# Feed-forward pipeline: folding of the squared hidden tiles, and a new order of the per-unit steps on Pool, PE, ACT and DVE

A Trainium2 kernel in raw Bass, reviewed for correctness before it was run.

## The reference

~~~python
import numpy as np
import jax
import jax.numpy as jnp
def _softmax(x, axis=-1):
    return jax.nn.softmax(x, axis=axis)
def _gelu(x):
    return jax.nn.gelu(x, approximate=True)
def _silu(x):
    return jax.nn.silu(x)
def _sigmoid(x):
    return jax.nn.sigmoid(x)
def _layernorm(x, axis=-1, eps=1e-05):
    m = jnp.mean(x, axis=axis, keepdims=True)
    v = jnp.var(x, axis=axis, keepdims=True)
    return (x - m) / jnp.sqrt(v + eps)
def _scatter_add(tgt, idx, src, axis=0):
    return tgt.at[idx].add(src)
def _segment_sum(src, seg, n):
    return jax.ops.segment_sum(src, seg, n)
kernel_name = 'mk_sandwich_d1_jaxref_r8_1482c4'
def setup_inputs(seed: int=0):
    np.random.seed(seed)
    _w = jnp.asarray
    def _L0_attn_setup():
        import jax, jax.numpy as jnp
        import numpy as np
        B, N, E = (2, 256, 256)
        H, D = (16, 128)
        BASE = 10000.0
        def rope(t, offset=0):
            d = t.shape[-1]
            pos = jnp.arange(t.shape[1], dtype=jnp.float32) + offset
            inv = BASE ** (-jnp.arange(0, d, 2, dtype=jnp.float32) / d)
            ang = pos[:, None] * inv[None, :]
            cos = jnp.cos(ang)[None, :, None, :]
            sin = jnp.sin(ang)[None, :, None, :]
            t1, t2 = (t[..., :d // 2], t[..., d // 2:])
            return jnp.concatenate([t1 * cos - t2 * sin, t2 * cos + t1 * sin], axis=-1)
        key = jax.random.key(seed)
        ks = jax.random.split(key, 6)
        s = lambda k, shape, fan: jax.random.normal(k, shape, jnp.float32) / np.sqrt(fan)
        return {'x': jax.random.normal(ks[0], (B, N, E), jnp.float32), 'Wq': s(ks[1], (H * D, E), E), 'Wkv': s(ks[2], (2 * D, E), E), 'Wkvh': s(ks[3], (2 * H, E), E), 'Wg': s(ks[4], (2 * H, E), E), 'Wout': s(ks[5], (E, H * D), H * D)}
    _L0_attn_in = _L0_attn_setup()
    def _L0_ffn_setup():
        import jax, jax.numpy as jnp
        import numpy as np
        GROUP_SIZE = 64
        def ternary_quant(w_fp32, g=GROUP_SIZE):
            w = w_fp32.astype(jnp.bfloat16)
            w_g = w.reshape(-1, g)
            scale = jnp.clip(jnp.mean(jnp.abs(w_g), axis=-1, keepdims=True), 1e-08, None)
            q = jnp.clip(jnp.round(w_g / scale), -1, 1)
            w_hat = (q * scale).reshape(w.shape)
            return w + jax.lax.stop_gradient(w_hat - w)
        def rms_norm(x):
            eps = jnp.finfo(x.dtype).eps.astype(jnp.float32)
            xf = x.astype(jnp.float32)
            inv = jax.lax.rsqrt(jnp.mean(xf * xf, axis=-1, keepdims=True) + eps)
            return (xf * inv).astype(x.dtype)
        key = jax.random.key(seed)
        k1, k2, k3 = jax.random.split(key, 3)
        B, S, D = (2, 256, 256)
        H = 4 * D
        x = jax.random.normal(k1, (B, S, D), dtype=jnp.float32).astype(jnp.bfloat16)
        w_gate_up = jax.random.normal(k2, (2 * H, D), dtype=jnp.float32) * 0.02
        w_proj = jax.random.normal(k3, (D, H), dtype=jnp.float32) * 0.02
        return {'x': x, 'w_gate_up': w_gate_up, 'w_proj': w_proj}
    _L0_ffn_in = _L0_ffn_setup()
    _d = {'L0_attn_x': _L0_attn_in['x'], 'L0_attn_Wq': _L0_attn_in['Wq'], 'L0_attn_Wkv': _L0_attn_in['Wkv'], 'L0_attn_Wkvh': _L0_attn_in['Wkvh'], 'L0_attn_Wg': _L0_attn_in['Wg'], 'L0_attn_Wout': _L0_attn_in['Wout'], 'L0_ffn_w_gate_up': _L0_ffn_in['w_gate_up'], 'L0_ffn_w_proj': _L0_ffn_in['w_proj']}
    _x0 = _d['L0_attn_x']
    _d['L0_attn_x'] = jax.random.normal(jax.random.fold_in(jax.random.key(seed), 1), (16, 256, 256), dtype=_x0.dtype)
    del _x0
    return _d
def reference(L0_attn_x, L0_attn_Wq, L0_attn_Wkv, L0_attn_Wkvh, L0_attn_Wg, L0_attn_Wout, L0_ffn_w_gate_up, L0_ffn_w_proj):
    def _L0_attn_ref(x, Wq, Wkv, Wkvh, Wg, Wout):
        import jax, jax.numpy as jnp
        import numpy as np
        B, N, E = (2, 256, 256)
        H, D = (16, 128)
        BASE = 10000.0
        def rope(t, offset=0):
            d = t.shape[-1]
            pos = jnp.arange(t.shape[1], dtype=jnp.float32) + offset
            inv = BASE ** (-jnp.arange(0, d, 2, dtype=jnp.float32) / d)
            ang = pos[:, None] * inv[None, :]
            cos = jnp.cos(ang)[None, :, None, :]
            sin = jnp.sin(ang)[None, :, None, :]
            t1, t2 = (t[..., :d // 2], t[..., d // 2:])
            return jnp.concatenate([t1 * cos - t2 * sin, t2 * cos + t1 * sin], axis=-1)
        b, n, _ = x.shape
        q = (x @ Wq.T).reshape(b, n, H, D)
        kv = x @ Wkv.T
        kv_head = x @ Wkvh.T
        g = x @ Wg.T
        log_f = jnp.concatenate([jnp.zeros((b, 1, 2 * H), jnp.float32), jax.nn.log_sigmoid(g)], axis=1)
        log_f_cumsum = jnp.cumsum(log_f, axis=1)[:, :-1]
        kv_head = kv_head * jnp.exp(log_f_cumsum)
        kv_head = jnp.cumsum(kv_head, axis=1)
        kp, vp = (kv[..., :D], kv[..., D:])
        kh, vh = (kv_head[..., :H], kv_head[..., H:])
        k = jnp.einsum('bnd,bnh->bnhd', kp, kh)
        v = jnp.einsum('bnd,bnh->bnhd', vp, vh)
        q = rope(q)
        k = rope(k)
        scale = 1.0 / np.sqrt(D)
        scores = jnp.einsum('bnhd,bmhd->bhnm', q, k) * scale
        mask = jnp.tril(jnp.ones((n, n), bool))
        scores = jnp.where(mask[None, None], scores, -jnp.inf)
        p = jax.nn.softmax(scores, axis=-1)
        o = jnp.einsum('bhnm,bmhd->bnhd', p, v).reshape(b, n, H * D)
        return o @ Wout.T
    def _L0_ffn_ref(x, w_gate_up, w_proj):
        import jax, jax.numpy as jnp
        import numpy as np
        GROUP_SIZE = 64
        def ternary_quant(w_fp32, g=GROUP_SIZE):
            w = w_fp32.astype(jnp.bfloat16)
            w_g = w.reshape(-1, g)
            scale = jnp.clip(jnp.mean(jnp.abs(w_g), axis=-1, keepdims=True), 1e-08, None)
            q = jnp.clip(jnp.round(w_g / scale), -1, 1)
            w_hat = (q * scale).reshape(w.shape)
            return w + jax.lax.stop_gradient(w_hat - w)
        def rms_norm(x):
            eps = jnp.finfo(x.dtype).eps.astype(jnp.float32)
            xf = x.astype(jnp.float32)
            inv = jax.lax.rsqrt(jnp.mean(xf * xf, axis=-1, keepdims=True) + eps)
            return (xf * inv).astype(x.dtype)
        wq_gu = ternary_quant(w_gate_up)
        gu = jnp.einsum('bsd,hd->bsh', x, wq_gu)
        gate, up = jnp.split(gu, 2, axis=-1)
        h = jax.nn.silu(gate) * up
        hn = rms_norm(h)
        wq_p = ternary_quant(w_proj)
        return jnp.einsum('bsh,dh->bsd', hn, wq_p)
    x = L0_attn_x
    x = x + _layernorm(_L0_attn_ref(_layernorm(x, axis=-1), L0_attn_Wq, L0_attn_Wkv, L0_attn_Wkvh, L0_attn_Wg, L0_attn_Wout), axis=-1)
    x = x + _layernorm(_L0_ffn_ref(_layernorm(x, axis=-1), L0_ffn_w_gate_up, L0_ffn_w_proj), axis=-1)
    return x
_drawn_inputs = setup_inputs
def setup_inputs(seed=0):
    import zlib
    import numpy as np
    out = dict(_drawn_inputs(seed))
    spreads = {}
    factors = {}
    for name, (base, spread) in spreads.items():
        noise = np.random.default_rng([zlib.crc32(name.encode()), seed]).standard_normal(out[name].shape)
        drawn = base * np.exp(spread * noise) if base else spread * noise
        out[name] = jnp.asarray(drawn.astype(out[name].dtype))
    for name, factor in factors.items():
        out[name] = (out[name] * factor).astype(out[name].dtype)
    return out
~~~

## The kernel before

This version passed the check below.

Parts that the change does not touch are left out, as marked.

~~~python
from contextlib import ExitStack
import numpy as np
import concourse.bass as bass
from concourse import mybir
F32 = mybir.dt.float32
F32R = mybir.dt.float32r
BF16 = mybir.dt.bfloat16
ACT = mybir.ActivationFunctionType
ALU = mybir.AluOpType
AX = mybir.AxisListType
P = 128
BATCH, N, E = 16, 256, 256
H, D = 16, 128
FF = 4 * E
GROUP = 64
LN_EPS = 1e-5
RMS_EPS = float(np.finfo(np.float32).eps)
ROPE_BASE = 10000.0
NT = N // P
ET = E // P
TILES = BATCH * NT
HP = 2
PAIRS = H // HP
STEPS = BATCH * PAIRS
FT = FF // P
MASKED = -1e30
ARENA = 15360
LAG = dict(project=0, cos=0, swap=0, key=0, rope=1, score=1, softmax=2, turn=3, value=4, out=5)
DRAIN = LAG["out"] + 3
VH_STEP = 1
FRONT = dict(turn=0, split=0, split_lo=1, keys=1, gates=2, gates_one=2, key_swap=2, key_cos=3, key_sin=3, key_rope=4,
             decay_a=3, decay_b=4, coef=5, weigh=5, sum=6, store=6, values=5, values_hi=6, values_lo=6, vh=7)
AHEAD = dict(stats_a=3, stats_b=4, invert=5, bias=6, norm_a=6, norm_b=7)
FIRST = dict(stats_a=0, stats_b=0, invert=0, bias=1, norm_a=1, norm_b=1, turn=2, split=2, split_lo=3, keys=3, gates=4,
             gates_one=4, key_swap=4, key_cos=5, key_sin=5, key_rope=6, decay_a=5, decay_b=5, coef=5, weigh=5, sum_late=5,
             store=6, values=5, values_hi=6, values_lo=6, vh=7)
TAIL = dict(copy=5, stats=7, invert=7, bias=8, norm_a=11, norm_b=12, add=14)
TAIL_LAST = dict(copy=5, stats=6, invert=6, bias=7, norm_a=7, norm_b=7, add=7)
FLAG = dict(stats=0, norm=1, turn=1, up=2, sum=3, down=3, z=3, out=4)
FDRAIN = FLAG["out"]
FLEAD = 8
FSTART = PAIRS + 1
FC = 2
WSTEP = dict(cast=1, sum=2, scale=3, above=8, below=10, decide=15, sign=16, change=16, finish=17, turn=23, copy=23,
             store_chunk=23, next_load=13)
CHUNKS = 6
ROUND = 2 * PAIRS
ROWS_STEP = 1
KH_LEAD = 2
PLACE_DVE = {PAIRS - 6: 0, PAIRS - 4: 1, PAIRS - 2: 2, PAIRS: 3}
PLACE_POOL = {PAIRS: 4, PAIRS + 1: 5}
def sandwich_kernel(nc, x, wq, wkv, wkvh, wg, wout, wgu, wproj, rope, out):
    ctx = ExitStack()
    with ctx:
        def sb(name, shape, dt=F32):
            return ctx.enter_context(nc.sbuf_tensor(name, shape, dt))
        def sem(name):
            return ctx.enter_context(nc.semaphore(name))
        X = sb("X", [P, TILES, E])
# ... lines 60 to 106 left out
        T = [carve(HP, 3 * P) for _ in range(2)]
# ... lines 108 to 129 left out
        QF = 4
# ... lines 131 to 147 left out
        used[0] = T_at
        sig = [carve(FC * N) for _ in range(2)]
        zn = [carve(NT, E) for _ in range(2)]
        assert used[0] <= front_at_word
        used[0] = front_at_word
        squares = [carve(FT, N)]
        used[0] = w_stage_at
        squares.append(carve(FT, N))
        res = [spare[:, i * NT * E:(i + 1) * NT * E].rearrange("p (t e) -> p t e", e=E) for i in range(2)]
        x2_hi, x2_lo = xt_hi, xt_lo
# ... lines 158 to 179 left out
        rows_dram = nc.dram_tensor("w_rows", [CHUNKS + 1, P, FF], F32, kind="Internal").ap()
        tern_dram = nc.dram_tensor("w_tern_t", [CHUNKS, P, FF // 2], F32, kind="Internal").ap()
        kh_dram = nc.dram_tensor("kh_rows", [BATCH, H, N], F32, kind="Internal").ap()
        psum = ctx.enter_context(nc.psum_tensor("psum", [P, 8, 512], F32))
        bank = [psum[:, i, :] for i in range(8)]
        Q_BANK, O_BANK, Y_BANK, F_BANK = bank[0], bank[5], bank[6], bank[7]
        S_BANK, PT_BANK = bank[1:3], bank[3:5]
        Z_BANK = [bank[4], bank[6]]
        heads = lambda ap, n: ap.rearrange("p (h n) -> p h n", n=n)
        consts = sem("consts")
        zeroed = sem("zeroed")
        tables_in = sem("tables_in")
        x_first, x_second, x_half, x_rest = (sem(f"x_{k}") for k in ("first", "second", "half", "rest"))
        w_in = {k: sem(f"w_in_{k}") for k in ("q0", "q1", "kv", "hg", "o")}
        w_turned, w_hi_done, w_lo_done = sem("w_turned"), sem("w_hi_done"), sem("w_lo_done")
        ln1_stats, ln1_aggr, ln1_eps, ln1_inv, ln1_biased, ln1_done = (
            sem(f"ln1_{k}") for k in ("stats", "aggr", "eps", "inv", "biased", "done"))
        xt_turned, xt_hi_done, xt_lo_done = sem("xt_turned"), sem("xt_hi_done"), sem("xt_lo_done")
        kg_ready, k_swapped, k_cos_done, k_sin_done, k_ready = (
            sem(k) for k in ("kg_ready", "k_swapped", "k_cos_done", "k_sin_done", "k_ready"))
        gate_exp, gate_one, decay_done, coef_done, kvw_done, cum_done = (
            sem(k) for k in ("gate_exp", "gate_one", "decay_done", "coef_done", "kvw_done", "cum_done"))
        v_ready, v_hi_done, v_lo_done, vh_turned, vh_copied = (
            sem(k) for k in ("v_ready", "v_hi_done", "v_lo_done", "vh_turned", "vh_copied"))
        kh_stored, kh_spread = sem("kh_stored"), sem("kh_spread")
        y_copied, ln2_stats, ln2_aggr, ln2_eps, ln2_inv, ln2_biased = (
            sem(k) for k in ("y_copied", "ln2_stats", "ln2_aggr", "ln2_eps", "ln2_inv", "ln2_biased"))
        ln2_done, x1_done = sem("ln2_done"), sem("x1_done")
        q_ready, q_swapped, q_cosined, q_sined, q_roped = (
            sem(k) for k in ("q_ready", "q_swapped", "q_cosined", "q_sined", "q_roped"))
        kh_in = [sem(f"kh_in{i}") for i in range(4)]
        k_scaled = sem("k_scaled")
        s_ready, s_max, p_exp, p_inv, p_ready = (
            sem(k) for k in ("s_ready", "s_max", "p_exp", "p_inv", "p_ready"))
        pt_ready, pt_hi_done, pt_lo_done, o_ready, o_hi_done, o_lo_done, y_added = (
            sem(k) for k in ("pt_ready", "pt_hi_done", "pt_lo_done", "o_ready", "o_hi_done", "o_lo_done", "y_added"))
        wt_rows, wt_in, wt_stored, wt_back = (sem(f"wt_{k}") for k in ("rows", "in", "stored", "back"))
        wt_cast, wt_summed, wt_scaled, wt_above, wt_compared, wt_decided, wt_signed, wt_changed, wt_done, wt_turned, wt_copied = (
            sem(f"wt_{k}") for k in ("cast", "summed", "scaled", "above", "compared", "decided", "signed", "changed", "done",
                                     "turned", "copied"))
        wgu_placed, wpr_placed = sem("wgu_placed"), sem("wpr_placed")
        x2_stats, x2_aggr, x2_eps, x2_neg, x2_inv, x2_biased, x2_norm, x2_turned, x2_hi_done, x2_lo_done = (
            sem(f"x2_{k}") for k in ("stats", "aggr", "eps", "neg", "inv", "biased", "norm", "turned", "hi_done",
                                     "lo_done"))
        gate_ready, up_ready, gate_silu, h_ready, h_squared, ht_hi_done, ht_lo_done = (
            sem(k) for k in ("gate_ready", "up_ready", "gate_silu", "h_ready", "h_squared", "ht_hi_done", "ht_lo_done"))
        h_added, h_summed, sum_ready, z_floored, z_ready = (
            sem(k) for k in ("h_added", "h_summed", "sum_ready", "z_floored", "z_ready"))
        z_stats, z_aggr, z_eps, z_neg, z_inv, z_biased, z_norm, res_done = (
            sem(k) for k in ("z_stats", "z_aggr", "z_eps", "z_neg", "z_inv", "z_biased", "z_norm", "res_done"))
        tile_done = sem("tile_done")
        stored = [sem(f"stored{i}") for i in range(2)]
        block = ctx.enter_context(nc.Block())
        def at_least(eng, s, value):
            if not (isinstance(value, int) and value <= 0):
                eng.wait_ge(s, value)
        def pair_at(g0, s, lag):
            g = g0 + (s - lag)
            if isinstance(g0, int) and not 0 <= g < STEPS:
                return None
            return g, (s - lag) % PAIRS, s < lag
        def front_at(g0, s, stage):
            if g0 == 0 and FIRST.get(stage) == s:
                return PAIRS
            if g0 + 2 * PAIRS < STEPS and AHEAD.get(stage) == s:
                return g0 + 2 * PAIRS
            if 0 < g0 and g0 + PAIRS < STEPS and FRONT.get(stage) == s:
                return g0 + PAIRS
        def tail_at(g0, s, stage):
            if g0 == STEPS and TAIL_LAST[stage] == s:
                return g0 - PAIRS
            back = TAIL[stage] // PAIRS
            if TAIL[stage] % PAIRS == s and g0 >= (back + 1) * PAIRS and (g0 < STEPS or back):
                return g0 - (back + 1) * PAIRS
        def head_count(g, j):
            return g * HP + (j + 1)
        def chunk_at(g0, s, stage):
            at = g0 + s - PAIRS - WSTEP[stage]
            if at % ROUND == 0 and 0 <= at < CHUNKS * ROUND:
# ... lines 259 to 263 left out
        def over_batches(eng, batch):
            for g0 in range(0, STEPS, PAIRS):
                batch(g0, g0 // PAIRS % 2, PAIRS)
            batch(STEPS, 0, DRAIN)
        def unit_at(u0, s, lag):
            u = u0 + (s - lag)
            if isinstance(u0, int) and not 0 <= u < BATCH:
                return None
            return u, (s - lag) % 2
        def last_unit(u):
            return isinstance(u, int) and u == BATCH - 1
        def early_unit_step(g0, s, step):
# ... lines 276 to 294 left out
        LATER, LATER_STEPS = 2 + QF // 2, (4, 9, 13, 15, 17, 18)
# ... lines 296 to 317 left out
        def _(sp):
# ... lines 319 to 396 left out
            for t in range(NT):
                sp.wait_ge(*((tile_done, t + 1) if t < NT - 1 else (res_done, BATCH)))
                sp.dma_start(out_rows[:, TILES - NT + t, :], res[1][:, t, :]).then_inc(stored[1], 16)
            sp.wait_ge(stored[0], 16 * BATCH // 2)
            sp.wait_ge(stored[1], 16 * BATCH // 2 + 16)
        @block.gpsimd
        def _(pool):
# ... lines 404 to 416 left out
            def invert_x(c0):
                pool.wait_ge(ln1_aggr, c0 + PAIRS)
                at_least(pool, ln1_done, c0)
                nc.gpsimd.tensor_tensor(ln1_rstd, ln1_agg[:, :, 1], eps[:, 0:1].to_broadcast([P, NT]), ALU.add)\
                    .then_inc(ln1_eps, PAIRS)
                pool.wait_ge(ln1_eps, c0 + PAIRS)
# ... lines 423 to 426 left out
            def key_rope(c0, par):
                pool.wait_ge(k_sin_done, c0 + PAIRS)
                pool.wait_ge(k_cos_done, c0 + PAIRS)
                at_least(pool, k_scaled, c0 - PAIRS)
                nc.gpsimd.tensor_tensor(keys[par], k_cos, k_swap, ALU.add).then_inc(k_ready, PAIRS)
            def invert_y(c0):
                pool.wait_ge(ln2_aggr, c0 + PAIRS)
                nc.gpsimd.tensor_tensor(ln2_rstd, ln2_agg[:, :, 1], eps[:, 0:1].to_broadcast([P, NT]), ALU.add)\
                    .then_inc(ln2_eps, PAIRS)
                pool.wait_ge(ln2_eps, c0 + PAIRS)
                nc.gpsimd.tensor_tensor(ln2_rstd, ln2_rstd, minus_half[:, 0:NT], ALU.pow).then_inc(ln2_inv, PAIRS)
            def residual(c0):
                pool.wait_ge(ln2_done, c0 + 2 * PAIRS)
                xs = x_tiles(c0)
                nc.gpsimd.tensor_tensor(xs, xs, y_norm, ALU.add).then_inc(x1_done, PAIRS)
            def queries_sin(g0, s):
                at = pair_at(g0, s, LAG["rope"])
# ... lines 444 to 448 left out
            def queries_add(g0, s):
                at = pair_at(g0, s, LAG["rope"])
                if at:
# ... lines 452 to 454 left out
                    at_least(pool, s_ready, (g - 2) * HP + HP)
                    nc.gpsimd.tensor_tensor(q_rot[p % 2], q_cos[p % 2], q_swap[p % 2], ALU.add).then_inc(q_roped, 1)
            def scale_keys(g0, par, s):
                at = pair_at(g0, s, LAG["key"])
# ... lines 459 to 474 left out
            def split_hidden(u, i, c):
                tiles = slice(c * FC, (c + 1) * FC)
                pool.wait_ge(ht_hi_done, u * (FT // FC) + (c + 1))
                nc.gpsimd.tensor_tensor(ht_lo[i][:, tiles, :], hid[i][:, tiles, :], ht_hi[i][:, tiles, :].bitcast(F32),
                                        ALU.subtract).then_inc(ht_lo_done, 1)
            def invert_x2(u):
                pool.wait_ge(x2_aggr, u * 2 * NT + 2 * NT)
                at_least(pool, x2_norm, u * NT)
                nc.gpsimd.tensor_tensor(x2_rstd, x2_agg[:, :, 1], eps[:, :].to_broadcast([P, NT]), ALU.add)\
                    .then_inc(x2_eps, 1)
                nc.gpsimd.tensor_tensor(x2_minus, x2_agg[:, :, 0], minus_one, ALU.mult).then_inc(x2_neg, 1)
                pool.wait_ge(x2_eps, u + 1)
                nc.gpsimd.tensor_tensor(x2_rstd, x2_rstd, minus_half[:, 0:NT], ALU.pow).then_inc(x2_inv, 1)
                pool.wait_ge(x2_neg, u + 1)
                pool.wait_ge(x2_inv, u + 1)
                nc.gpsimd.tensor_tensor(x2_bias, x2_minus, x2_rstd, ALU.mult).then_inc(x2_biased, 1)
            def invert_z(u, i):
                pool.wait_ge(z_floored, u + 1)
                pool.wait_ge(z_aggr, u * 2 * NT + 2 * NT)
                at_least(pool, z_norm, u * NT)
                nc.gpsimd.tensor_tensor(z_rstd, z_agg[:, :, 1], z_floor[i], ALU.add).then_inc(z_eps, 1)
                nc.gpsimd.tensor_tensor(z_minus, z_agg[:, :, 0], minus_one, ALU.mult).then_inc(z_neg, 1)
                pool.wait_ge(z_eps, u + 1)
                nc.gpsimd.tensor_tensor(z_rstd, z_rstd, minus_half[:, 0:NT], ALU.pow).then_inc(z_inv, 1)
                pool.wait_ge(z_neg, u + 1)
                pool.wait_ge(z_inv, u + 1)
                nc.gpsimd.tensor_tensor(z_bias, z_minus, z_rstd, ALU.mult).then_inc(z_biased, 1)
            def add_x(u, i):
                pool.wait_ge(z_norm, u * NT + NT)
                at_least(pool, stored[i], (u - i) * 8)
                nc.gpsimd.tensor_tensor(res[i], zn[i], x_batch(u), ALU.add).then_inc(res_done, 1)
            def place_down(g0, s):
                c = place_at(g0, s, PLACE_POOL)
                if c is not None:
                    j = c - (CHUNKS - ET)
                    pool.wait_ge(wt_back, 16 * CHUNKS)
                    pool.wait_ge(q_ready, STEPS)
                    nc.gpsimd.tensor_copy(wpr_t[:, :, j * P:(j + 1) * P],
                                          w_final[c].bitcast(BF16).rearrange("p (f c) -> p f c", c=P)).then_inc(wpr_placed, 1)
            def step(u0, s):
                at = unit_at(u0, s, FLAG["up"])
                if at:
                    split_hidden(*at, 0)
                at = unit_at(u0, s, FLAG["stats"])
                if at:
                    invert_x2(at[0])
                at = unit_at(u0, s, FLAG["up"])
                if at:
                    split_hidden(*at, 1)
                at = unit_at(u0, s, FLAG["out"])
                if at and not last_unit(at[0]):
                    add_x(*at)
                at = unit_at(u0, s, FLAG["z"])
                if at:
                    invert_z(*at)
                at = unit_at(u0, s, FLAG["up"])
                if at:
                    split_hidden(*at, 2)
                    split_hidden(*at, 3)
            def batch(g0, par, steps):
                for s in range(steps):
                    if not is_first(g0, s - 1):
                        queries_sin(g0, s)
                        queries_add(g0, s)
                    normalise(g0, s)
                    scale_keys(g0, par, s)
                    c0 = front_at(g0, s, "invert")
                    if c0 is not None:
                        invert_x(c0)
                    c0 = tail_at(g0, s, "invert")
                    if c0 is not None:
                        invert_y(c0)
                    c0 = front_at(g0, s, "key_sin")
                    if c0 is not None:
                        key_sin(c0)
                    c0 = front_at(g0, s, "key_rope")
                    if c0 is not None:
                        key_rope(c0, 1 - par)
                    c0 = tail_at(g0, s, "add")
                    if c0 is not None:
                        residual(c0)
                    place_down(g0, s)
                    early_unit_step(g0, s, step)
            invert_x(0)
            pool.wait_ge(tables_in, 16)
            key_sin(0)
            key_rope(0, 0)
            queries_sin(0, LAG["rope"])
# ... lines 563 to 566 left out
        def _(pe):
# ... lines 568 to 711 left out
            def weights_turn(g0, s):
                c0 = chunk_at(g0, s, "turn")
                if c0 is not None:
# ... lines 715 to 719 left out
                    last.then_inc(wt_turned, ROUND)
            def up(u, i, c):
                if c == 0:
                    pe.wait_ge(x2_lo_done, u + 1)
# ... lines 724 to 727 left out
                for half, gone in enumerate((gate_silu, h_ready)):
                    at_least(pe, gone, u * (FT // FC) + (c - 1))
                    for j in range(FC):
                        col = half * FF + (c * FC + j) * P
                        parts = [(k, part[i]) for k in range(ET) for part in (x2_hi, x2_lo)]
                        for n, (k, part) in enumerate(parts):
# ... lines 734 to 736 left out
                    last.then_inc((gate_ready, up_ready)[half], 1)
            def sum_tiles(u, i, tiles):
                at_least(pe, z_floored, u)
                for t in range(NT):
                    for f in tiles:
                        last = nc.tensor.matmul(O_BANK[:, t:t + 1], squares[i][:, f, t * P:(t + 1) * P], ones[:, :],
                                                start=t == 0 and f == 0, stop=f == tiles[-1], skip_group_check=True)
                last.then_inc(sum_ready, 1)
            def down(u, i):
                for c in range(FT // FC):
                    if last_unit(u) and c == FT // FC - 1:
                        pe.wait_ge(h_added, u * 2 + 1)
                        pe.wait_ge(h_squared, (u + 1) * (FT // FC))
                        sum_tiles(u, i, [*range(FC), *range(2 * FC, FT)])
                    pe.wait_ge(ht_lo_done, u * (FT // FC) + (c + 1))
                    if c == 0:
                        if isinstance(u, int) and u == 1:
                            pe.wait_ge(y_copied, STEPS)
                        at_least(pe, z_norm, (u - 1) * NT)
                    for t in range(NT):
                        parts = [(f, part[i]) for f in range(c * FC, (c + 1) * FC) for part in (ht_hi, ht_lo)]
                        for n, (f, part) in enumerate(parts):
                            last = nc.tensor.matmul(Z_BANK[i][:, t * E:(t + 1) * E], part[:, f, t * P:(t + 1) * P],
                                                    wpr_t[:, f, :], start=c == 0 and t == 0 and n == 0, stop=f == FT - 1,
                                                    skip_group_check=True)
                last.then_inc(z_ready, 1)
            def step(u0, s):
                at = unit_at(u0, s, FLAG["up"])
                if at:
                    up(*at, 0)
                at = unit_at(u0, s, FLAG["up"])
                if at:
                    up(*at, 1)
                at = unit_at(u0, s, FLAG["down"])
                if at:
                    u, i = at
                    down(u, i)
                    if not last_unit(u):
                        pe.wait_ge(h_summed, u + 1)
                        sum_tiles(u, i, range(FC))
                at = unit_at(u0, s, FLAG["up"])
                if at:
                    up(*at, 2)
                at = unit_at(u0, s, FLAG["turn"])
                if at:
                    u, i = at
                    pe.wait_ge(x2_norm, u * NT + NT)
                    at_least(pe, x2_lo_done, u)
                    for k in range(ET):
                        for t in range(NT):
                            last = nc.tensor.transpose(F_BANK[:, k * N + t * P:k * N + (t + 1) * P],
                                                       x2n[i][:, t, k * P:(k + 1) * P], ident[:, :])
                    last.then_inc(x2_turned, 1)
                at = unit_at(u0, s, FLAG["up"])
                if at:
                    up(*at, 3)
            def batch(g0, par, steps):
                for s in range(steps):
                    turn(g0, par, s)
                    value(g0, par, s)
                    c0 = front_at(g0, s, "vh")
                    if c0 is not None:
                        turn_vh(c0, 1 - par)
                    project(g0, par, s)
                    score(g0, par, s)
                    if is_first(g0, s - VH_STEP):
                        turn_vh(0, 0)
                    c0 = front_at(g0, s, "keys")
                    if c0 is not None:
                        project_keys(c0, 1 - par)
                    weights_turn(g0, s)
                    for i in later_turns(g0, s):
# ... lines 809 to 831 left out
        def _(act):
# ... lines 833 to 934 left out
                    nc.scalar.activation(small3[:, 50:51], minus_one[:, 0:1], ACT.Silu)
            def activate(u, i, c):
                act.wait_ge(gate_ready, u * (FT // FC) + (c + 1))
                at_least(act, h_ready, u * (FT // FC) + (c - 1))
                nc.scalar.activation(sig[c % 2], bank[c % 2 * 2], ACT.Silu).then_inc(gate_silu, 1)
            def high_hidden(u, i, c):
                tiles = slice(c * FC, (c + 1) * FC)
                act.wait_ge(h_ready, u * (FT // FC) + (c + 1))
                at_least(act, z_ready, u - 1)
                nc.scalar.activation(ht_hi[i][:, tiles, :], hid[i][:, tiles, :], ACT.Copy).then_inc(ht_hi_done, 1)
            def square_hidden(u, i, c):
                tiles = slice(c * FC, (c + 1) * FC)
                act.wait_ge(h_ready, u * (FT // FC) + (c + 1))
                at_least(act, sum_ready, u - 1)
                nc.scalar.activation(squares[i][:, tiles, :], hid[i][:, tiles, :], ACT.Square).then_inc(h_squared, 1)
            def norm_x2(u, i):
                act.wait_ge(x2_biased, u + 1)
                at_least(act, x2_turned, u - 1)
                for t in range(NT):
                    nc.scalar.activation(x2n[i][:, t, :], x_batch(u)[:, t, :], ACT.Identity, bias=x2_bias[:, t:t + 1],
                                         scale=x2_rstd[:, t:t + 1]).then_inc(x2_norm, 1)
            def norm_z(u, i):
                act.wait_ge(z_biased, u + 1)
                at_least(act, res_done, u - 1)
                for t in range(NT):
                    nc.scalar.activation(zn[i][:, t, :], Z_BANK[i][:, t * E:(t + 1) * E], ACT.Identity, bias=z_bias[:, t:t + 1],
                                         scale=z_rstd[:, t:t + 1]).then_inc(z_norm, 1)
            def step(u0, s):
                at = unit_at(u0, s, FLAG["out"])
                if at:
                    norm_z(*at)
                at = unit_at(u0, s, FLAG["up"])
                if at:
                    activate(*at, 0)
                    high_hidden(*at, 0)
                    activate(*at, 1)
                    high_hidden(*at, 1)
                at = unit_at(u0, s, FLAG["norm"])
                if at:
                    norm_x2(*at)
                at = unit_at(u0, s, FLAG["up"])
                if at:
                    square_hidden(*at, 0)
                    square_hidden(*at, 1)
                    activate(*at, 2)
                at = unit_at(u0, s, FLAG["turn"])
                if at:
                    u, i = at
                    act.wait_ge(x2_turned, u + 1)
                    at_least(act, up_ready, (u - 1) * (FT // FC))
                    nc.scalar.activation(x2_hi[i][:, :, :].rearrange("p k n -> p (k n)"), F_BANK, ACT.Copy)\
                        .then_inc(x2_hi_done, 1)
                at = unit_at(u0, s, FLAG["up"])
                if at:
                    high_hidden(*at, 2)
                    activate(*at, 3)
                    square_hidden(*at, 2)
                    high_hidden(*at, 3)
                    square_hidden(*at, 3)
            def batch(g0, par, steps):
                for s in range(steps):
                    exponent(g0, s)
                    first_silu(g0, s)
                    c0 = front_at(g0, s, "gates")
                    if c0 is not None:
                        gates(c0)
# ... lines 1001 to 1042 left out
        def _(dve):
# ... lines 1044 to 1080 left out
            def gates_one(c0):
                dve.wait_ge(gate_exp, c0 + PAIRS)
                nc.vector.tensor_scalar(gate_e[rows, :], gate_e[rows, :], 1.0, None, ALU.add).then_inc(gate_one, PAIRS)
            def decays(c0, half):
                dve.wait_ge(gate_one, c0 + PAIRS)
# ... lines 1086 to 1099 left out
            def sum_kv(c0, par):
                dve.wait_ge(kvw_done, c0 + PAIRS)
                at_least(dve, kh_stored, c0 * (16 // PAIRS) - 16)
                nc.vector.tensor_tensor_scan(kv_cum[par][rows, :], ones[rows, :].to_broadcast([2 * H, N]), kvw[rows, :], 0.0,
                                             ALU.mult, ALU.add)\
                    .then_inc(cum_done, PAIRS)
            def values_lo(c0, par):
# ... lines 1107 to 1135 left out
            def maxima(g0, s, j):
                at = pair_at(g0, s, LAG["score"])
                if at:
# ... lines 1139 to 1144 left out
                    nc.vector.tensor_tensor_reduce(tb[:, j, 0:2 * P], S_BANK[j][:, 0:2 * P], mask[:, :], -1.0, -MASKED,
                                                   ALU.add, ALU.min, nmax[p % 4][:, 2 * j:2 * j + 1])
                    nc.vector.tensor_tensor_reduce(tb[:, j, 2 * P:3 * P], S_BANK[j][:, 2 * P:3 * P], mask[:, P:2 * P], -1.0,
                                                   -MASKED, ALU.add, ALU.min, nmax[p % 4][:, 2 * j + 1:2 * j + 2])\
                        .then_inc(s_max, 1)
            def invert_sums(g0, s):
# ... lines 1151 to 1176 left out
            def weights_sum(g0, s):
                c0 = chunk_at(g0, s, "sum")
                if c0 is not None:
                    dve.wait_ge(wt_cast, chunks_done(c0))
                    nc.vector.tensor_reduce(w_sums, heads(w_bf, GROUP), AX.X, ALU.add, apply_absolute_value=True)\
                        .then_inc(wt_summed, ROUND)
            def weights_scale(g0, s):
# ... lines 1184 to 1222 left out
            def weights_finish(g0, s):
                c0 = chunk_at(g0, s, "finish")
                if c0 is not None:
                    dve.wait_ge(wt_changed, chunks_done(c0))
                    nc.vector.tensor_tensor(w_tern, w_bf, w_signs, ALU.add).then_inc(wt_done, ROUND)
            def place_up(g0, s):
                c = place_at(g0, s, PLACE_DVE)
# ... lines 1230 to 1235 left out
            def multiply(u, i, c):
                tiles = slice(c * FC, (c + 1) * FC)
                dve.wait_ge(gate_silu, u * (FT // FC) + (c + 1))
                dve.wait_ge(up_ready, u * (FT // FC) + (c + 1))
                at_least(dve, ht_lo_done, (u - 1) * (FT // FC))
                at_least(dve, h_squared, (u - 1) * (FT // FC))
                nc.vector.tensor_tensor(hid[i][:, tiles, :].rearrange("p f n -> p (f n)"), sig[c % 2], bank[c % 2 * 2 + 1],
                                        ALU.mult).then_inc(h_ready, 1)
            def add_squares(u, i, c):
                a, b = (squares[i][:, (c + k) * FC:(c + k + 1) * FC, :] for k in range(2))
                dve.wait_ge(h_squared, u * (FT // FC) + (c + 2))
                nc.vector.tensor_tensor(a, a, b, ALU.add).then_inc(h_added, 1)
            def sum_squares(u, i):
                a, b = (squares[i][:, k * FC:(k + 1) * FC, :] for k in (0, 2))
                dve.wait_ge(h_added, u * 2 + 2)
                nc.vector.tensor_tensor(a, a, b, ALU.add).then_inc(h_summed, 1)
            def stats_x2(u):
                dve.wait_ge(x1_done, u * PAIRS + 2 * PAIRS)
                at_least(dve, x2_biased, u)
                for t in range(NT):
                    nc.vector.bn_stats(x2_stat[:, t, :], x_batch(u)[:, t, :]).then_inc(x2_stats, 1)
                dve.wait_ge(x2_stats, u * NT + NT)
                for t in range(NT):
                    nc.vector.bn_aggr(x2_agg[:, t, :], x2_stat[:, t, :]).then_inc(x2_aggr, 2)
            def sum_floor(u, i):
                dve.wait_ge(sum_ready, u + 1)
                at_least(dve, z_eps, u - 1)
                nc.vector.tensor_scalar(z_floor[i], O_BANK[:, 0:NT], LN_EPS / FF, LN_EPS * RMS_EPS, ALU.mult, ALU.add)\
                    .then_inc(z_floored, 1)
            def add_x(u, i, t):
                dve.wait_ge(z_norm, u * NT + t + 1)
                if t == 0:
                    dve.wait_ge(stored[i], (u - i) * 8)
                nc.vector.tensor_tensor(res[i][:, t, :], zn[i][:, t, :], x_batch(u)[:, t, :], ALU.add)\
                    .then_inc(tile_done if t < NT - 1 else res_done, 1)
            def stats_z(u, i):
                if last_unit(u):
                    sum_floor(u, i)
                dve.wait_ge(z_ready, u + 1)
                at_least(dve, z_biased, u)
                for t in range(NT):
                    nc.vector.bn_stats(z_stat[:, t, :], Z_BANK[i][:, t * E:(t + 1) * E]).then_inc(z_stats, 1)
                if not last_unit(u):
                    sum_floor(u, i)
                dve.wait_ge(z_stats, u * NT + NT)
                for t in range(NT):
                    nc.vector.bn_aggr(z_agg[:, t, :], z_stat[:, t, :]).then_inc(z_aggr, 2)
            def step(u0, s):
                at = unit_at(u0, s, FLAG["up"])
                if at:
                    multiply(*at, 0)
                at = unit_at(u0, s, FLAG["out"])
                if at and last_unit(at[0]):
                    for t in range(NT):
                        add_x(*at, t)
                at = unit_at(u0, s, FLAG["sum"])
                if at and not last_unit(at[0]):
                    add_squares(*at, 2)
                    sum_squares(*at)
                at = unit_at(u0, s, FLAG["stats"])
                if at:
                    stats_x2(at[0])
                at = unit_at(u0, s, FLAG["up"])
                if at:
                    multiply(*at, 1)
                at = unit_at(u0, s, FLAG["z"])
                if at:
                    stats_z(*at)
                at = unit_at(u0, s, FLAG["up"])
                if at:
                    multiply(*at, 2)
                at = unit_at(u0, s, FLAG["turn"])
                if at:
                    u, i = at
                    dve.wait_ge(x2_hi_done, u + 1)
                    nc.vector.tensor_tensor(x2_lo[i][:, :, :].rearrange("p k n -> p (k n)"), F_BANK,
                                            x2_hi[i][:, :, :].rearrange("p k n -> p (k n)").bitcast(F32), ALU.subtract)\
                        .then_inc(x2_lo_done, 1)
                at = unit_at(u0, s, FLAG["up"])
                if at:
                    add_squares(*at, 0)
                    multiply(*at, 3)
            def batch(g0, par, steps):
                if isinstance(g0, int) and g0 == 0:
                    dve.wait_ge(x_second, 16)
                for s in range(steps):
                    weights_sum(g0, s)
                    weights_above(g0, s)
                    weights_below(g0, s)
                    weights_sign(g0, s)
                    c0 = front_at(g0, s, "split_lo")
                    if c0 is not None:
                        split_x(c0, 1 - par)
                    c0 = front_at(g0, s, "key_cos")
                    if c0 is not None:
                        keys_cos(c0)
                    for half, stage in enumerate(("decay_a", "decay_b")):
                        c0 = front_at(g0, s, stage)
                        if c0 is not None:
                            decays(c0, half)
                    c0 = front_at(g0, s, "coef")
                    if c0 is not None:
                        coefs(c0)
                    c0 = front_at(g0, s, "sum")
                    if c0 is not None:
                        sum_kv(c0, 1 - par)
                    c0 = tail_at(g0, s, "stats")
                    if c0 is not None:
                        stats_y(c0)
                        gather_y(c0)
                    invert_sums(g0, s)
# ... lines 1347 to 1419 left out
_INS = ["L0_attn_x", "L0_attn_Wq", "L0_attn_Wkv", "L0_attn_Wkvh", "L0_attn_Wg", "L0_attn_Wout", "L0_ffn_w_gate_up",
        "L0_ffn_w_proj"]
def kernel(**inputs):
# ... lines 1423 to 1427 left out
    args = [nc.dram_tensor(name, a.shape, F32, kind="ExternalInput").ap() for name, a in arrays.items()]
    out = nc.dram_tensor("out", (BATCH, N, E), F32, kind="ExternalOutput").ap()
# ... lines 1430 to 1432 left out
~~~

## The change

The change trims PE work and stalls in the feed-forward steps. Pool adds the last two partial tiles of squares (`fold_squares`), so PE sums one tile per token block, and that sum moves behind `up(u, 2)` so that PE need not wait for it right after `down`. ACT normalises the previous output only after the first two hidden chunks, and DVE reads the RMS sum at the end of the step. For the last unit Pool computes the norm coefficients ahead of the pending residual add, which shortens the tail.

~~~diff
--- before.py
+++ after.py
@@ -226,9 +226,9 @@
         h_added, h_summed, sum_ready, z_floored, z_ready = (
             sem(k) for k in ("h_added", "h_summed", "sum_ready", "z_floored", "z_ready"))
         z_stats, z_aggr, z_eps, z_neg, z_inv, z_biased, z_norm, res_done = (
             sem(k) for k in ("z_stats", "z_aggr", "z_eps", "z_neg", "z_inv", "z_biased", "z_norm", "res_done"))
-        tile_done = sem("tile_done")
+        tile_done, h_folded = sem("tile_done"), sem("h_folded")
         stored = [sem(f"stored{i}") for i in range(2)]
         block = ctx.enter_context(nc.Block())
         def at_least(eng, s, value):
             if not (isinstance(value, int) and value <= 0):
@@ -502,8 +502,12 @@
             def add_x(u, i):
                 pool.wait_ge(z_norm, u * NT + NT)
                 at_least(pool, stored[i], (u - i) * 8)
                 nc.gpsimd.tensor_tensor(res[i], zn[i], x_batch(u), ALU.add).then_inc(res_done, 1)
+            def fold_squares(u, i):
+                pool.wait_ge(h_summed, u + 1)
+                nc.gpsimd.tensor_tensor(squares[i][:, 0, :], squares[i][:, 0, :], squares[i][:, 1, :], ALU.add)\
+                    .then_inc(h_folded, 1)
             def place_down(g0, s):
                 c = place_at(g0, s, PLACE_POOL)
                 if c is not None:
                     j = c - (CHUNKS - ET)
@@ -520,18 +524,26 @@
                     invert_x2(at[0])
                 at = unit_at(u0, s, FLAG["up"])
                 if at:
                     split_hidden(*at, 1)
+                at = unit_at(u0, s, FLAG["sum"])
+                if at and not last_unit(at[0]):
+                    fold_squares(*at)
+                at = unit_at(u0, s, FLAG["z"])
+                if at and last_unit(at[0]):
+                    invert_z(*at)
+                at = unit_at(u0, s, FLAG["up"])
+                if at:
+                    split_hidden(*at, 2)
                 at = unit_at(u0, s, FLAG["out"])
                 if at and not last_unit(at[0]):
                     add_x(*at)
+                at = unit_at(u0, s, FLAG["up"])
+                if at:
+                    split_hidden(*at, 3)
                 at = unit_at(u0, s, FLAG["z"])
-                if at:
+                if at and not last_unit(at[0]):
                     invert_z(*at)
-                at = unit_at(u0, s, FLAG["up"])
-                if at:
-                    split_hidden(*at, 2)
-                    split_hidden(*at, 3)
             def batch(g0, par, steps):
                 for s in range(steps):
                     if not is_first(g0, s - 1):
                         queries_sin(g0, s)
@@ -770,14 +782,16 @@
                 at = unit_at(u0, s, FLAG["down"])
                 if at:
                     u, i = at
                     down(u, i)
-                    if not last_unit(u):
-                        pe.wait_ge(h_summed, u + 1)
-                        sum_tiles(u, i, range(FC))
                 at = unit_at(u0, s, FLAG["up"])
                 if at:
                     up(*at, 2)
+                at = unit_at(u0, s, FLAG["sum"])
+                if at and not last_unit(at[0]):
+                    u, i = at
+                    pe.wait_ge(h_folded, u + 1)
+                    sum_tiles(u, i, (0,))
                 at = unit_at(u0, s, FLAG["turn"])
                 if at:
                     u, i = at
                     pe.wait_ge(x2_norm, u * NT + NT)
@@ -959,17 +973,17 @@
                 for t in range(NT):
                     nc.scalar.activation(zn[i][:, t, :], Z_BANK[i][:, t * E:(t + 1) * E], ACT.Identity, bias=z_bias[:, t:t + 1],
                                          scale=z_rstd[:, t:t + 1]).then_inc(z_norm, 1)
             def step(u0, s):
-                at = unit_at(u0, s, FLAG["out"])
-                if at:
-                    norm_z(*at)
                 at = unit_at(u0, s, FLAG["up"])
                 if at:
                     activate(*at, 0)
                     high_hidden(*at, 0)
                     activate(*at, 1)
                     high_hidden(*at, 1)
+                at = unit_at(u0, s, FLAG["out"])
+                if at:
+                    norm_z(*at)
                 at = unit_at(u0, s, FLAG["norm"])
                 if at:
                     norm_x2(*at)
                 at = unit_at(u0, s, FLAG["up"])
@@ -1274,10 +1288,8 @@
                 dve.wait_ge(z_ready, u + 1)
                 at_least(dve, z_biased, u)
                 for t in range(NT):
                     nc.vector.bn_stats(z_stat[:, t, :], Z_BANK[i][:, t * E:(t + 1) * E]).then_inc(z_stats, 1)
-                if not last_unit(u):
-                    sum_floor(u, i)
                 dve.wait_ge(z_stats, u * NT + NT)
                 for t in range(NT):
                     nc.vector.bn_aggr(z_agg[:, t, :], z_stat[:, t, :]).then_inc(z_aggr, 2)
             def step(u0, s):
@@ -1314,8 +1326,11 @@
                 at = unit_at(u0, s, FLAG["up"])
                 if at:
                     add_squares(*at, 0)
                     multiply(*at, 3)
+                at = unit_at(u0, s, FLAG["z"])
+                if at and not last_unit(at[0]):
+                    sum_floor(*at)
             def batch(g0, par, steps):
                 if isinstance(g0, int) and g0 == 0:
                     dve.wait_ge(x_second, 16)
                 for s in range(steps):
~~~

## The check

The check is the build for the chip, then a run in the instruction-level simulator with its race detector on. The run must end, and the outputs must be finite and agree with the reference within bounds. The ways it can end:

A. it passes
B. a data race: two accesses to the same memory (SBUF, PSUM or DRAM) that nothing orders, a PSUM bank conflict among them
C. a semaphore race: a wait that different increments can meet, or an increment or clear that is not ordered with a wait and can change what the wait sees
D. deadlock or hang: instructions wait on each other for ever, whether the build finds the cycle, the simulator stops, or the run times out
E. NaN or inf turns up in an output or on the way
F. wrong values: finite, but they differ from the reference by more than the check allows
G. a read of memory that was never written or still holds another tile's data, or an access out of bounds
H. the build refuses the kernel: no space, an operand or instruction that the hardware rules do not allow, or a check of the builder such as low-precision accumulation
I. the chip stops the program with an error

## The review, before the run

Let u be the unit in `up`. One step then covers sum/down/z for u-1, out for u-2, norm/turn for u+1 and stats for u+2.

**Squares chain: safe.** `sum_squares` puts tiles 0:2 plus 4:6 into 0:2 and raises `h_summed`. Pool waits `h_summed, u + 1`, adds tile 1 into tile 0 and raises `h_folded`. PE waits `h_folded, u + 1` and raises `sum_ready`. ACT overwrites the buffer two units later, after `at_least(act, sum_ready, u - 1)`. Each semaphore gets one increment per non-last unit. The last unit keeps its own path: `h_added` reaches 2·15+1 = 31 after `add_squares(15, 0)`.

**O_BANK: safe.** With tiles `(0,)`, the t=0 matmul has start and clears the bank's bits. The t=1 matmul finds its column's bit clear and overwrites, as the Trainium skill's PSUM page describes. `at_least(pe, z_floored, u)` keeps the next sum behind the previous `sum_floor`. `sum_floor` waits `sum_ready`.

**Z banks and norm state: safe.** `down(u-1)` waits `z_norm` ≥ 2(u-2), so the same bank's `norm_z(u-3)` is done. `invert_z` waits for the previous unit's `z_norm` before it rewrites `z_rstd` and `z_bias`. `stats_z` waits `z_biased` before it rewrites `z_agg`. `z_floor[i]` is guarded by `z_eps`.

**Deadlock: none found.**
- PE's sum needs Pool's fold. The fold follows `split_hidden(u, 1)`, which needs ACT `high_hidden(u, 1)`, DVE `multiply(u, 1)` and PE `up(u, 1)`, all earlier in their streams.
- Pool's closing `invert_z(u-1)` needs DVE's closing `sum_floor`, which needs PE's sum.
- ACT's moved `norm_z(u-2)` needs the previous step's `invert_z` and `res_done` ≥ u-3, both from earlier steps. Pool's `add_x(u-2)` comes after it.

**Shapes, dtypes, numerics.** The fold runs on two [P, N] slices that are already written. The total is the same apart from rounding order.

**Least trusted: `res_done` in the drain.** This semaphore has two incrementing engines. Pool's `add_x` raises it for units 0 to 14. DVE's `add_x` raises it for unit 15 at t = 1, through `tile_done if t < NT - 1 else res_done`. The SP loop is hidden, but the final counts (128 on `stored[0]`, 144 on `stored[1]`) imply one store for each of units 0 to 14. The store of unit 14 then presumably waits `res_done` ≥ 15.

In the old step where z is unit 15 and out is unit 14, Pool ran `add_x(14)` and then `invert_z(15)`. DVE's increment followed through `z_biased`, `norm_z(15)` and `z_norm`, so Pool's fifteenth increment always came first.

The new Pool order takes `if at and last_unit(at[0]): invert_z(*at)` before `add_x(14)`. The remaining possible edges do not restore the order:
- `norm_z(15)` waits `res_done` ≥ 14, which covers units 0 to 13 only.
- DVE `add_x(15)` waits `z_norm` 31 and 32, and `stored[1]` ≥ 112. That is the seven odd stores up to unit 13.
- `stats_z(15)` waits `sum_ready`, `z_ready` and `z_biased` ≥ 15, none of which follows `add_x(14)`.

After `z_biased` reaches 16, Pool's 512-element add for unit 14 runs beside two ACT norms and two DVE adds. At count 14, either Pool's or DVE's increment can make 15. If DVE's comes first, SP stores `res[0]` while Pool is still writing it.

Pool probably wins in time, so the values would look right. Nothing enforces it, however, and a race detector on semaphores should object to a wait that two unordered increments can satisfy. SP's last wait, `(res_done, BATCH)`, needs all 16 and is unaffected. A separate semaphore for the last unit, or `add_x(14)` ahead of `invert_z(15)`, would close it.

Chances: A 13%, B 8%, C 72%, D 2%, E 0.5%, F 2%, G 1%, H 1%, I 0.5%.

Forecast: C.

## The result

The version failed with a semaphore race.

~~~text
SemaphoreRace: SP (I-430) waits for semaphore $218 res_done >= 15, which can be met by Pool (I-2653) (incremented it to 15) and also by DVE (I-20425) (incremented it to 16): on hardware the wait may pass after either.
~~~

## The repair

A later version passed the same check. Against the failing version:

~~~diff
--- before.py
+++ after.py
@@ -389,19 +389,19 @@
             out_rows = out.rearrange("b (t p) e -> p (b t) e", p=P)
             with sp.Fori(0, BATCH - 3, 2) as u:
                 for i in range(2):
                     rows = out_rows[:, bass.ds(address((u + i) * NT), NT), :]
                     sp.wait_ge(res_done, u + i + 1)
                     sp.dma_start(rows, res[i]).then_inc(stored[i], 16)
             sp.wait_ge(res_done, BATCH - 1)
             sp.dma_start(out_rows[:, TILES - 2 * NT:TILES - NT, :], res[0]).then_inc(stored[0], 16)
             for t in range(NT):
-                sp.wait_ge(*((tile_done, t + 1) if t < NT - 1 else (res_done, BATCH)))
+                sp.wait_ge(tile_done, t + 1)
                 sp.dma_start(out_rows[:, TILES - NT + t, :], res[1][:, t, :]).then_inc(stored[1], 16)
             sp.wait_ge(stored[0], 16 * BATCH // 2)
             sp.wait_ge(stored[1], 16 * BATCH // 2 + 16)
         @block.gpsimd
         def _(pool):
             nc.gpsimd.memset(minus_half[:, :], -0.5).then_inc(zeroed, 1)
             nc.gpsimd.memset(ident[:, :], 0.0).then_inc(zeroed, 1)
             nc.gpsimd.memset(ident_bf[:, :], 0.0).then_inc(zeroed, 1)
             nc.gpsimd.memset(eps[:, :], LN_EPS).then_inc(zeroed, 1)
@@ -1275,19 +1275,19 @@
                 dve.wait_ge(sum_ready, u + 1)
                 at_least(dve, z_eps, u - 1)
                 nc.vector.tensor_scalar(z_floor[i], O_BANK[:, 0:NT], LN_EPS / FF, LN_EPS * RMS_EPS, ALU.mult, ALU.add)\
                     .then_inc(z_floored, 1)
             def add_x(u, i, t):
                 dve.wait_ge(z_norm, u * NT + t + 1)
                 if t == 0:
                     dve.wait_ge(stored[i], (u - i) * 8)
                 nc.vector.tensor_tensor(res[i][:, t, :], zn[i][:, t, :], x_batch(u)[:, t, :], ALU.add)\
-                    .then_inc(tile_done if t < NT - 1 else res_done, 1)
+                    .then_inc(tile_done, 1)
             def stats_z(u, i):
                 if last_unit(u):
                     sum_floor(u, i)
                 dve.wait_ge(z_ready, u + 1)
                 at_least(dve, z_biased, u)
                 for t in range(NT):
                     nc.vector.bn_stats(z_stat[:, t, :], Z_BANK[i][:, t * E:(t + 1) * E]).then_inc(z_stats, 1)
                 dve.wait_ge(z_stats, u * NT + NT)
                 for t in range(NT):
~~~

## Which parts matter

Each of these was run through the same check:

- only the part of the repair at lines 398 to 398 (from `sp.wait_ge(*((tile_done, t + 1) if t < NT - 1 else (res_done, BATCH)))`) of the failing version: failed with a semaphore race, as before
- only the part of the repair at lines 1284 to 1284 (from `.then_inc(tile_done if t < NT - 1 else res_done, 1)`) of the failing version: deadlocked ("DeadlockException: Deadlock detected! / simulate(): machine quiescent with 5 timeline(s) still parked — deadlock: /   core 0 I-20432: parked on SemWait { wait: SyncWait { sync_type: semaphore, id: 97, ant_name: Some("barrier_Pool_Activation_PE_DVE_SP_release"), wait_mode: sem_ge_imm, wait_value: Some(1), wait_reg: None }, receive_overhead_ns: 4 }")

## Why

**The fault.** `res_done` has incrementing instructions on two engines. Pool's `add_x` raises it once per unit for units 0 to 14 (`res[i], zn[i], x_batch(u), ALU.add).then_inc(res_done, 1)`). DVE's `add_x` raises it once, for unit 15 at t = 1, through `.then_inc(tile_done if t < NT - 1 else res_done, 1)`.

On SP, the loop `sp.Fori(0, BATCH - 3, 2)` ends at u = 12, i = 1, so its waits reach 14 and it stores units 0 to 13. Next comes `sp.wait_ge(res_done, BATCH - 1)`, the wait for 15 that the message names, followed by the store of `res[0]`. Its purpose is to learn that Pool has finished unit 14. Pool's fifteenth increment is unit 14; DVE's increment, the sixteenth in the simulated run, is unit 15 at t = 1.

**Why the order was lost.** The order was set on Pool, in the drain step where "z" is unit 15 and "out" is unit 14; DVE's increment comes one step later in its own stream. Before the change, Pool ran `add_x(14)` and then `invert_z(15)`. DVE's increment follows `invert_z(15)` through `z_biased`, ACT's `norm_z(15)` and `z_norm`, so Pool's fifteenth increment came first.

The change places `if at and last_unit(at[0]): invert_z(*at)` ahead of Pool's `add_x`. DVE's chain now starts before `add_x(14)`. No other visible wait brings the order back:
- `at_least(act, res_done, u - 1)` at u = 15 asks for 14.
- `dve.wait_ge(stored[i], (u - i) * 8)` asks for 112, the seven odd stores up to unit 13.
- `z_norm` counts 31 and 32 come from ACT, which does not wait for `add_x(14)`.

From count 14, either engine may therefore make 15. In the run Pool came first (15) and DVE second (16). The detector objected because nothing enforces that.

**The repair.** It has two lines. DVE's `.then_inc(tile_done, 1)` takes DVE off `res_done`, which then has only Pool's fifteen increments, so 15 can only mean that unit 14 is done. SP's `sp.wait_ge(tile_done, t + 1)` moves the wait for the last tile to where its increment now goes. `tile_done` is raised only by DVE, to 1 and then 2. This is a cure, because each of these two semaphores now has one incrementing engine in the visible code.

The runs of parts show that each line needs the other:
- With the SP line alone, DVE still raises `res_done`, and the same kind of failure is reported. By count, `tile_done` would then stop at 1 while SP asks for 2. No run shown reports that.
- With the DVE line alone, the simulator deadlocks. In code order, SP stores the first tile after `tile_done` 1 and then waits for `res_done` 16. DVE's t = 1 add, the last increment that wait relied on, now raises `tile_done` to 2. `res_done` stops at 15, so SP waits for ever. The printed timeline is parked on the release of a barrier that names all five engines, which fits SP never arriving. The other four parked timelines are not printed.

**Not involved.** `fold_squares` with `h_folded`, the moved `sum_tiles`, ACT's moved `norm_z` and DVE's moved `sum_floor` all remain in the passing version. So does the early `invert_z(15)`: the order itself is allowed once DVE no longer shares `res_done`. Putting `add_x(14)` back ahead of `invert_z(15)` should also restore the old order; not run.

**Not settled.** The failing run gives no output values, so it does not show whether the result was right with Pool first. Other uses of `res_done` in lines left out cannot be excluded, though the counts of 15 and 16 fit the visible code exactly.

## On a chip

Harm is possible: the engines order themselves only through semaphores, so if DVE's increment came before Pool's fifteenth, SP could store `res[0]` while it still held unit 12's result in whole or in part. This rests on the code and on the Trainium skill's page "Trainium Architecture — The Big Picture"; nothing shown tells how often Pool would lose, and no chip run is shown.

## The review in hindsight

The review was right in letter and cause. The deciding step was asking which engines increment `res_done` and finding two: "This semaphore has two incrementing engines." It then walked the drain step with real unit numbers, z = 15 and out = 14, and tested edges that might still order the increments, among them 14 for `norm_z(15)`, 112 for `stored[1]`, and 31 and 32 for `z_norm`.

The SP loop was hidden. The review inferred the wait for 15 from the final counts 128 and 144 and marked it with "presumably". The repair's context lines show `sp.wait_ge(res_done, BATCH - 1)` followed by the store of `res[0]`, as inferred.

Its first suggested cure, a separate semaphore for the last unit, is what the repair does by moving DVE's last increment to `tile_done`. The review left unsaid that SP's final wait must move with it. The run with only the DVE line changed shows the deadlock that otherwise follows. This gap concerns the cure and does not touch the forecast.

## What to carry to other kernels

When a change reorders steps within one engine's stream, list the semaphores raised by more than one engine and check that every wait below the full count is still met by one fixed set of increments. The old program order may have been the only thing that ordered them. Walk the drain trips separately, since a special path for the last unit is where a second engine may take over an increment. When an increment moves to another semaphore, move its wait in the same edit: here one half alone left the race and the other half alone deadlocked.
